# A change to a kernel

A Trainium2 kernel in raw Bass. Each change is traced through the code before it is run; then its result is given, and at the end why.

## The inputs

From the reference program:

~~~python
kernel_name = 'mk_xattn_ffn_d2_seqx_r8_d462a8'
~~~

The reference program's inputs, by name, type and shape:

~~~text
x: float32 [16, 128, 128]
ctx_1024: float32 [16, 128, 128]
L0_xattn_WQ: float32 [128, 128]
L0_xattn_WK: float32 [128, 128]
L0_xattn_WV: float32 [128, 128]
L0_xattn_WO: float32 [128, 128]
L0_xattn_bO: float32 [128]
L0_ffn_rw1: float32 [128, 128]
L0_ffn_rb1: float32 [128]
L0_ffn_rw2: float32 [128, 8]
L0_ffn_rb2: float32 [8]
L0_ffn_ew1: float32 [8, 128, 256]
L0_ffn_eb1: float32 [8, 256]
L0_ffn_ew2: float32 [8, 256, 128]
L0_ffn_eb2: float32 [8, 128]
L1_xattn_Wq: float32 [128, 128]
L1_xattn_bq: float32 [128]
L1_xattn_Wk: float32 [128, 128]
L1_xattn_bk: float32 [128]
L1_xattn_Wv: float32 [128, 128]
L1_xattn_bv: float32 [128]
L1_xattn_Wo: float32 [128, 128]
L1_xattn_bo: float32 [128]
L1_ffn_sim_matrix: float32 [128, 16]
L1_ffn_gates: float32 [16]
L1_ffn_q_proj: float32 [16, 128, 128]
L1_ffn_k_proj: float32 [16, 128, 128]
L1_ffn_v_proj: float32 [16, 128, 128]
L1_ffn_o_proj: float32 [16, 128, 128]
~~~

## The kernel

This version passes the check below. Parts that the changes do not touch are left out, as marked.

~~~python
import concourse.bass as bass
from concourse import mybir
from contextlib import ExitStack
import numpy as np
F32, F32R, BF16, U32 = mybir.dt.float32, mybir.dt.float32r, mybir.dt.bfloat16, mybir.dt.uint32
ALU = mybir.AluOpType
ACT = mybir.ActivationFunctionType
AX = mybir.AxisListType
B, S, D = 16, 128, 128
H, HD = 16, 8
KD = 4
QUADS, PER = 4, 4
SLOTS = 32
NEGMAX = 24
E0, H0 = 8, 256
HC = H0 // 128
E1 = 16
G, GT = 4, 4
GW = GT * S
EPS = 1e-5
TINY = 1e-24
SCALE = HD ** -0.5
SCALE1 = D ** -0.5
def r2(ap):
    return ap.bitcast(F32)
class Core:
    def __init__(self, nc, ctx):
        self.nc, self.ctx, self.phases = nc, ctx, 0
        self.bank = [ctx.enter_context(nc.psum_tensor(f"bank{i}", [128, 512], F32)) for i in range(8)]
        self.rooms, self.ew_place, self.proj_place = ExitStack(), ExitStack(), ExitStack()
        self.x = self.sb("x_res", [128, B, D])
    def sb(self, name, shape, dt=F32):
        return self.ctx.enter_context(self.nc.sbuf_tensor(name, shape, dt))
    def room(self):
        self.rooms.close()
        return lambda *what: self.at(self.rooms, *what)
    def at(self, stack, name, shape, dt=F32):
        return stack.enter_context(self.nc.sbuf_tensor(f"{name}_{self.phases}", shape, dt))
    def sem(self, name):
        one = self.nc.alloc_semaphore(name=name)
        self.sems.append(one)
        return one
    def phase(self, build, a):
        self.sems = []
        self.phases += 1
        PASSED.append(self.sem(f"passed{self.phases}"))
        build(self.nc, self, a)
        self.nc.clear_and_free_semaphores(self.sems)
        self.nc.all_engine_barrier()
def chain(eng, sem):
    count = [0]
    def link(ins):
        count[0] += 1
        ins.then_inc(sem, 1)
        eng.wait_ge(sem, count[0])
    return link
PASSED = []
def stand(eng, sem, value):
    eng.wait_ge(sem, value)
    eng.sem_inc(PASSED[-1], 1)
def setup(nc, k, a):
    sb, sem = k.sb, k.sem
    k.ident = sb("ident", [128, 128])
    k.identr = sb("identr", [128, 128], F32R)
    k.identb = sb("identb", [128, 128], BF16)
    k.mask1 = sb("mask1", [128, S])
    k.mask_qk = sb("mask_qk", [128, PER, S], BF16)
    k.ones = sb("ones", [128, 128])
    k.iota = sb("iota", [128, E1])
    k.sel0 = sb("sel0", [128, E0, 128], F32R)
    k.sel1 = sb("sel1", [128, E1, 128], F32R)
    k.mhalf = sb("mhalf", [128, B])
    k.rope = sb("rope", [128, 2, HD])
    k.wq, k.wkv, k.wo, k.bo = [], [], [], []
    everywhere = lambda name: a[name].partition_broadcast(128)
    loads = [(k.x[:], a["x"]), (k.ident[:], a["c_ident"]), (k.mask1[:], a["c_mask"]),
             (k.iota[:], a["c_iota"]), (k.rope[:], a["c_rope"])]
    for n in range(2):
        k.wq.append(sb(f"wq{n}", [128, 128]))
        k.wkv.append(sb(f"wkv{n}", [128, 256]))
        k.wo.append(sb(f"wo{n}", [128, 128]))
        k.bo.append(sb(f"bo{n}", [128, 128]))
    k.bq = sb("bq", [128, 128])
    k.bkv = sb("bkv", [128, 256])
    k.sim = sb("sim", [128, E1])
    k.gates = sb("gates", [128, E1])
    own = [[(k.wq[n][:], a[f"wqT{n}"]), (k.wkv[n][:, 0:128], a[f"wkT{n}"]), (k.wkv[n][:, 128:256], a[f"wvT{n}"]),
            (k.wo[n][:], a[f"woT{n}"]), (k.bo[n][:], everywhere(f"bo{n}"))] for n in range(2)]
    loads += own[0]
    k.rw1 = sb("rw1", [128, 128])
    k.rb1 = sb("rb1", [128, 1])
    k.rw2 = sb("rw2", [128, E0])
    k.rb2 = sb("rb2", [128, E0])
    k.eb1 = sb("eb1", [128, E0, HC])
    k.eb2 = sb("eb2", [128, D])
    k.sn = sb("sn", [128, E1])
    k.sig = sb("sig", [128, E1])
    k.sq, k.nrm = sb("sim_sq", [128, E1]), sb("sim_nrm", [128, 2, E1])
    k.xn = sb("xn", [128, 2, D])
    k.xnT = sb("xnT", [128, 2, S])
    k.stat = sb("stat", [128, 2, 6])
    k.mv = sb("mv", [128, 2, 2])
    k.rstd = sb("rstd", [128, 2, 1])
    k.on = sb("on", [128, 2, D])
    k.ot = sb("ot", [128, 2, S])
    proj_o = sb("proj_o", [128, E1, 128])
    k.p1 = [k.at(k.proj_place, f"proj{n}", [128, E1, 128]) for n in range(3)] + [proj_o]
    k.ew1 = k.at(k.ew_place, "ew1", [128, E0, H0])
    k.ew2 = k.at(k.ew_place, "ew2", [128, E0, HC, D])
    later = [[(k.rw1[:], a["rw1"]), (k.rb1[:], a["rb1"]), (k.rw2[:], a["rw2"]), (k.rb2[:], everywhere("rb2")),
              (k.ew1[:], a["ew1"]), (k.eb1[:], a["eb1"]), (k.ew2[:], a["ew2"]),
              (k.eb2[0:E0, :], a["eb2"]), (k.eb2[E0:2 * E0, :], a["eb2"]),
              (k.sim[:], a["sim"]), (k.gates[:], everywhere("gates")),
              (k.bq[:], everywhere("bq")), (k.bkv[:, 0:128], everywhere("bk")),
              (k.bkv[:, 128:256], everywhere("bv"))] + own[1],
             [(k.p1[n][:], a[f"proj{n}"]) for n in range(4)]]
    k.weights_in = [nc.alloc_semaphore(name=f"weights_in{n}") for n in range(2)]
    k.weight_loads = [len(group) for group in later]
    attention_room(k)
    s_load, s_pool, s_c, s_z = sem("setup_load"), sem("setup_pool"), sem("setup_dve"), sem("zeroed")
    with nc.Block() as block:
        @block.sync
        def _(sp):
            for dst, src in loads:
                sp.dma_start(dst, src).then_inc(s_load, 16)
            sp.wait_ge(s_load, 16 * len(loads))
            for group, done in zip(later, k.weights_in):
                for dst, src in group:
                    sp.dma_start(dst, src).then_inc(done, 16)
        @block.gpsimd
        def _(pool):
            zero_pads(pool, k, s_z)
            pool.memset(k.ones[:], 1.0).then_inc(s_pool, 1)
            pool.memset(k.mhalf[:], -0.5).then_inc(s_pool, 1)
            pool.wait_ge(s_pool, 2)
        @block.vector
        def _(dve):
            zero_apart(dve, k)
            dve.wait_ge(s_load, 16 * len(loads))
            dve.tensor_copy(k.identr[:], k.ident[:]).then_inc(s_c, 1)
            dve.tensor_copy(k.identb[:], k.ident[:]).then_inc(s_c, 1)
            dve.tensor_copy(k.mask_qk[:], k.mask1[:].unsqueeze(1).broadcast_to([128, PER, S])).then_inc(s_c, 1)
            dve.wait_ge(s_c, 3)
def zero_pads(pool, k, done):
    for n in range(2):
        pool.memset(r2(k.kpad[n][:]), 0.0).then_inc(done, 1)
        pool.memset(r2(k.qpad[n][:]), 0.0).then_inc(done, 1)
        pool.memset(k.vaug[n][:], 0.0).then_inc(done, 1)
    pool.wait_ge(done, 6)
    for n in range(2):
        pool.memset(r2(k.kpad[n][:, :, NEGMAX:NEGMAX + 2]), 1.0).then_inc(done, 1)
        pool.memset(k.vaug[n][:, :, HD], 1.0).then_inc(done, 1)
    pool.wait_ge(done, 10)
def zero_apart(dve, k):
    for n in range(2):
        dve.memset(r2(k.kexp[n][:]), 0.0)
        dve.memset(r2(k.q2exp[n][:]), 0.0)
def attention_room(k):
    sb = k.room()
    k.kpad = [sb(f"kpad{n}", [128, H, SLOTS], F32R) for n in range(2)]
    k.qpad = [sb(f"qpad{n}", [128, H, SLOTS], F32R) for n in range(2)]
    k.kexp = [sb(f"kexp{n}", [128, QUADS, PER, S], F32R) for n in range(2)]
    k.q2exp = [sb(f"q2exp{n}", [128, QUADS, PER, S], F32R) for n in range(2)]
    k.vaug = [sb(f"vaug{n}", [128, H, SLOTS]) for n in range(2)]
    k.ctxc = sb("ctxc", [128, 2, S])
    k.qraw = sb("qraw", [128, 2, D])
    k.kvraw = sb("kvraw", [128, 2, 2 * D])
    k.pve = sb("pve", [128, 2, QUADS * S])
    k.rt = sb("rope_tmp", [128, 2, 2, D])
    k.kd = [sb(f"kd{n}", [128, QUADS, S], F32R) for n in range(KD)]
    k.q1 = [sb(f"q1{n}", [128, QUADS, S], F32R) for n in range(2)]
    k.q2 = [sb(f"q2{n}", [128, QUADS, S], F32R) for n in range(2)]
    k.pt = [sb(f"pt{n}", [128, PER, S]) for n in range(QUADS)]
    k.negm = sb("negm", [128, 2, H])
    k.rden = sb("rden", [128, 2, H])
def ffn_room(k, n):
    k.rooms.close()
    k.ew_place.close()
    if n:
        k.proj_place.close()
        k.p1l = [k.at(k.proj_place, f"proj_low{m}", [128, E1, 128], F32R) for m in range(3)]
    else:
        k.ew1l = k.at(k.ew_place, "ew1_low", [128, E0, H0], F32R)
        k.ew2l = k.at(k.ew_place, "ew2_low", [128, E0, HC, D], F32R)
    sb = k.room()
    k.tn, k.tT = sb("t", [128, B, D]), sb("tT", [128, B, S])
    k.stat16, k.mv16, k.rstd16 = sb("stat16", [128, B, 6]), sb("mv16", [128, B, 2]), sb("rstd16", [128, B])
    k.wT, k.wpad = sb("wT", [128, B * S], F32R), sb("wpad", [128, B, 128], F32R)
    k.lg, k.ex, k.sel, k.tmp, k.best = (sb(s, [128, B, E1]) for s in ("logits", "ex", "chosen", "tmp", "best"))
    k.top, k.rn = sb("top", [128, 3, B]), sb("rn", [128, 2, B])
    k.hs, k.hw = ([sb(f"{s}{m}", [128, GW]) for m in range(2)] for s in ("hs", "hw"))
    k.zh, k.zl = ([sb(f"{s}{m}", [128, GW], F32R) for m in range(4)] for s in ("z_high", "z_low"))
    k.yT = sb("yT", [128, GW])
    if n:
        k.p1h = [sb(f"proj_high{m}", [128, E1, 128], F32R) for m in range(3)]
        k.oT, k.pT, k.vt, k.probs = (sb(s, [128, GW]) for s in ("oT", "probsT", "v_rows", "probs"))
        k.qkv = [sb(f"qkv{m}", [128, GW]) for m in range(3)]
        k.nm4 = sb("nm4", [128, 3 * GT])
    else:
        k.ew1h, k.ew2h = sb("ew1_high", [128, E0, H0], F32R), sb("ew2_high", [128, E0, HC, D], F32R)
        k.th, k.tl = sb("tT_high", [128, B, S], F32R), sb("tT_low", [128, B, S], F32R)
        k.silu = sb("router_silu", [128, G, GW])
def attention(nc, k, a, n):
    rope = n == 1
    if n:
        attention_room(k)
        s_z = k.sem("zeroed_again")
        with nc.Block() as block:
            @block.gpsimd
            def _(pool):
                zero_pads(pool, k, s_z)
            @block.vector
            def _(dve):
                zero_apart(dve, k)
                dve.wait_ge(k.weights_in[0], 16 * k.weight_loads[0])
    ctxT = a["ctxT"]
    IN, TK, TQ, SC, ST, PV = k.bank[0], k.bank[1], k.bank[2], k.bank[3:5], k.bank[5:7], k.bank[7]
    sem = lambda s: k.sem(f"L{n}_{s}")
    (xn_r, kv_r, kvc_r, xt_r, xtc_r, q_r, qc_r, kpad_r, ktr_r, kd_r, qpad_r, qtr_r, q1_r, vaug_r,
     s_r, max_r, slot_r, rez_r, q2tr_r, q2_r, st_r, exp_r, prob_r, pv_r, pvc_r, otr_r, on_r, ot_r, otc_r, op_r,
     res_r, var_r, rstd_r, kspin_r, khi_r, qspin_r, qhi_r, den_r, slot0_r, stat_r, bias_r, bo_r, qbias_r) = map(sem, (
        "xn", "kv", "kv_copied", "xT", "xT_copied", "q", "q_copied", "kpad", "k_turned", "kd",
        "qpad", "q_turned", "q1", "vaug", "scores", "max", "slots", "rezeroed", "q2_turned", "q2",
        "scoresT", "exp", "probs", "pv", "pv_copied", "pv_turned", "o", "oT", "oT_copied", "outproj",
        "residual", "var", "rstd", "k_spun", "k_high", "q_spun", "q_high", "den", "slot0", "stat", "k_bias", "x_bias", "q_bias"))
    kexp_r = [sem(f"kexp{m}") for m in range(2)]
    ctx_in = [sem(f"ctx_in{m}") for m in range(2)]
    q2exp_r = [sem(f"q2exp{m}") for m in range(2)]
    if n:
        prob_r = exp_r
    def early(b, by=2):
        return isinstance(b, int) and b < by
    def steps(eng, step):
        for b in range(-1, KD):
            step(b, b % KD)
        with eng.Fori(1, B // KD - 1) as i:
            for m in range(KD):
                step(i * KD + m, m)
        for b in range(B - KD, B + 2):
            step(b, b % KD)
    def isin(b):
        return not isinstance(b, int) or 0 <= b < B
    with nc.Block() as block:
        @block.sync
        def _(sp):
            def load_ctx(b, par):
                if not early(b):
                    stand(sp, kv_r, b - 1)
                sp.dma_start(k.ctxc[:, par, :], ctxT[:, bass.ds(b * S, S)]).then_inc(ctx_in[par], 16)
            def apart(dst, src, done):
                for j in range(PER):
                    rows = slice(SLOTS * j, SLOTS * (j + 1))
                    sp.dma_start(r2(dst[rows, :, j, :]), r2(src[rows, :, :])).then_inc(done, 16)
            def step(b, m):
                par, p, pp = m % 2, b + 1, 1 - m % 2
                if isin(b + 2):
                    load_ctx(b + 2, par)
                if isin(p):
                    stand(sp, kd_r, p + 1)
                    if not early(p):
                        sp.wait_ge(s_r, QUADS * (p - 1))
                    apart(k.kexp[pp], k.kd[(m + 1) % KD], kexp_r[pp])
                if isin(b):
                    stand(sp, q2_r, b + 1)
                    if not early(b):
                        sp.wait_ge(st_r, QUADS * (b - 1))
                    apart(k.q2exp[par], k.q2[par], q2exp_r[par])
            load_ctx(0, 0)
            steps(sp, step)
        @block.gpsimd
        def _(pool):
            def step(b, m):
                par, p, pp, s = m % 2, b + 1, 1 - m % 2, b - 1
                if isin(p + 1):
                    rstd(pool, k, p + 1, par, var_r, rstd_r)
                if isin(s):
                    stand(pool, q2tr_r, s + 1)
                    pool.memset(r2(k.qpad[pp][:, :, NEGMAX:NEGMAX + 2]), 0.0).then_inc(rez_r, 1)
                if isin(b):
                    if not early(b):
                        stand(pool, pv_r, QUADS * (b - 1))
                    heads = lambda t: t.rearrange("p (h d) -> p h d", d=HD)
                    v = heads(k.kvraw[:, par, D:2 * D])
                    if rope:
                        pool.tensor_tensor(k.vaug[par][:, :, 0:HD], v, heads(k.bkv[:, D:2 * D]), ALU.add).then_inc(vaug_r, 1)
                    else:
                        pool.tensor_copy(k.vaug[par][:, :, 0:HD], v).then_inc(vaug_r, 1)
                    pool.wait_ge(xn_r, b + 1)
                    pool.tensor_tensor(tile_of(k.x, b), tile_of(k.x, b), k.bo[n][:], ALU.add).then_inc(bo_r, 1)
                if isin(p):
                    stand(pool, qc_r, p + 1)
                    if isin(s):
                        stand(pool, rez_r, s + 1)
                    src = k.qraw[:, pp, :]
                    if rope:
                        pool.tensor_tensor(src, src, k.bq[:], ALU.add).then_inc(qbias_r, 1)
                        pool.wait_ge(qbias_r, p + 1)
                        src = spin(pool, k, src, 1, qspin_r, 4 * p)
                    split(pool, k.qpad[pp], src, (0, 1), 2, qhi_r, p, qpad_r)
                if isin(s) and n == 0:
                    for q in range(QUADS):
                        stand(pool, exp_r, QUADS * s + q + 1)
                        pool.affine_select(out=k.pt[q][:], in_=k.pt[q][:], compare_op=ALU.is_ge, fill=0.0, base=0,
                                           pattern=[[0, PER], [1, S]], channel_multiplier=-1).then_inc(prob_r, 1)
            rstd(pool, k, 0, 0, var_r, rstd_r)
            steps(pool, step)
        @block.scalar
        def _(act):
            def exps(s, quads):
                for q in quads:
                    act.wait_ge(st_r, QUADS * s + q + 1)
                    if not early(s, 1):
                        act.wait_ge(pv_r, QUADS * (s - 1) + q + 1)
                    act.activation(k.pt[q][:], ST[q % 2][:], ACT.Exp, scale=SCALE).then_inc(exp_r, 1)
            def step(b, m):
                par, p, pp, s, t = m % 2, b + 1, 1 - m % 2, b - 1, b - 2
                if isin(p):
                    act.wait_ge(kv_r, p + 1)
                    act.wait_ge(xt_r, p + 1)
                    if not early(p):
                        act.wait_ge(kpad_r, 2 * (p - 1))
                        act.wait_ge(vaug_r, p - 1)
                    act.activation(k.kvraw[:, pp, :], IN[:, 0:256], ACT.Copy).then_inc(kvc_r, 1)
                    if not early(p):
                        act.wait_ge(q_r, p - 1)
                    act.activation(k.xnT[:, pp, :], IN[:, 384:512], ACT.Copy).then_inc(xtc_r, 1)
                if isin(t):
                    act.wait_ge(pv_r, QUADS * (t + 1))
                    if not early(t):
                        act.wait_ge(otr_r, t - 1)
                    act.activation(k.pve[:, par, :], PV[:], ACT.Copy).then_inc(pvc_r, 1)
                if isin(p):
                    act.wait_ge(q_r, p + 1)
                    if not early(p):
                        act.wait_ge(qpad_r, 2 * (p - 1))
                    act.activation(k.qraw[:, pp, :], IN[:, 256:384], ACT.Copy).then_inc(qc_r, 1)
                    act.wait_ge(ktr_r, p + 1)
                    if not early(p, KD):
                        act.wait_ge(st_r, QUADS * (p - KD + 1))
                        act.wait_ge(kexp_r[pp], 32 * (p - pp))
                    act.activation(k.kd[(m + 1) % KD][:], TK[:], ACT.Copy).then_inc(kd_r, 1)
                if isin(s):
                    exps(s, (0, 1))
                if isin(t):
                    act.wait_ge(ot_r, t + 1)
                    if not early(t):
                        act.wait_ge(op_r, t - 1)
                    act.activation(k.ot[:, par, :], IN[:, 0:128], ACT.Copy).then_inc(otc_r, 1)
                if isin(s):
                    exps(s, (2, 3))
                if isin(b):
                    act.wait_ge(q2tr_r, b + 1)
                    if not early(b):
                        act.wait_ge(q2exp_r[par], 32 * (b - par))
                    act.activation(k.q2[par][:], TK[:], ACT.Copy).then_inc(q2_r, 1)
                if isin(p):
                    act.wait_ge(qtr_r, p + 1)
                    if not early(p):
                        act.wait_ge(s_r, QUADS * (p - 1))
                    act.activation(k.q1[pp][:], TQ[:], ACT.Copy).then_inc(q1_r, 1)
            steps(act, step)
        @block.vector
        def _(dve):
            def maxima(b, par, quads):
                for q in quads:
                    dve.wait_ge(s_r, QUADS * b + q + 1)
                    dve.tensor_reduce(k.negm[:, par, PER * q:PER * q + PER],
                                      SC[q % 2][:].rearrange("p (h s) -> p h s", s=S), AX.X, ALU.max,
                                      negate=True).then_inc(max_r, 1)
            def step(b, m):
                par, p, pp, t = m % 2, b + 1, 1 - m % 2, b - 2
                if isin(p + 1):
                    moments(dve, k, p + 1, par, stat_r, var_r)
                if isin(p):
                    if not early(p):
                        dve.wait_ge(ktr_r, p - 1)
                    dve.wait_ge(kvc_r, p + 1)
                    src = k.kvraw[:, pp, 0:D]
                    if rope:
                        dve.tensor_tensor(src, src, k.bkv[:, 0:D], ALU.add).then_inc(bias_r, 1)
                        dve.wait_ge(bias_r, p + 1)
                        src = spin(dve, k, src, 0, kspin_r, 4 * p)
                    split(dve, k.kpad[pp], src, (0, 2), 1, khi_r, p, kpad_r)
                if isin(b):
                    maxima(b, par, (0, 1))
                if isin(t):
                    dve.wait_ge(otr_r, t + 1)
                    pv = TQ[:].rearrange("p (h d) -> p h d", d=SLOTS)
                    dve.reciprocal(k.rden[:, par, :], pv[:, :, HD]).then_inc(den_r, 1)
                    dve.wait_ge(den_r, t + 1)
                    if not early(t):
                        dve.wait_ge(ot_r, t - 1)
                    dve.tensor_tensor(k.on[:, par, :].rearrange("p (h d) -> p h d", d=HD), pv[:, :, 0:HD],
                                      k.rden[:, par, :].unsqueeze(2).broadcast_to([128, H, HD]), ALU.mult).then_inc(on_r, 1)
                if isin(b):
                    maxima(b, par, (2, 3))
                    dve.wait_ge(max_r, QUADS * (b + 1))
                    dve.wait_ge(qtr_r, b + 1)
                    slot = k.qpad[par][:, :, NEGMAX:NEGMAX + 2]
                    dve.tensor_copy(slot[:, :, 0], k.negm[:, par, :]).then_inc(slot0_r, 1)
                    dve.wait_ge(slot0_r, b + 1)
                    dve.tensor_tensor(slot[:, :, 1], k.negm[:, par, :], r2(slot[:, :, 0]), ALU.subtract)\
                       .then_inc(slot_r, 1)
                if isin(p + 1):
                    normed(dve, k, p + 1, par, k.xn[:, par, :], rstd_r, xn_r, xt_r, b + 1)
                if isin(t):
                    dve.wait_ge(op_r, t + 1)
                    dve.wait_ge(bo_r, t + 1)
                    xt = tile_of(k.x, t)
                    dve.tensor_tensor(xt, IN[:, 128:256], xt, ALU.add).then_inc(res_r, 1)
            norm(dve, k, 0, 0, k.xn[:, 0, :], stat_r, var_r, rstd_r, xn_r, None, 0)
            steps(dve, step)
        @block.tensor
        def _(pe):
            def step(b, m):
                par, p, pp, s, t = m % 2, b + 1, 1 - m % 2, b - 1, b - 2
                def pass1(quads):
                    for q in quads:
                        if not early(QUADS * b + q):
                            pe.wait_ge(max_r, QUADS * b + q - 1)
                        if n == 0:
                            pe.matmul(SC[q % 2][:], k.identb[:], k.mask_qk[:], start=True, stop=False,
                                      skip_group_check=True)
                        pe.matmul(SC[q % 2][:], k.q1[par][:, q, :], k.kexp[par][:, q, :, :], start=n == 1,
                                  stop=True, skip_group_check=n == 0).then_inc(s_r, 1)
                def pass2(quads):
                    for q in quads:
                        if not early(QUADS * s + q):
                            pe.wait_ge(exp_r, QUADS * s + q - 1)
                        pe.matmul(ST[q % 2][:], k.kd[(m - 1) % KD][:, q, :], k.q2exp[pp][:, q, :, :], start=True,
                                  stop=True).then_inc(st_r, 1)
                if isin(p):
# ... lines 433 to 440 left out
                if isin(t):
                    pe.wait_ge(vaug_r, t + 1)
                    if not early(t, 1):
                        pe.wait_ge(pvc_r, t)
                    for q in range(QUADS):
                        pe.wait_ge(prob_r, QUADS * t + q + 1)
                        for j in range(PER):
                            mm = pe.matmul(PV[SLOTS * j:SLOTS * (j + 1), q * S:q * S + S],
                                           k.vaug[par][:, PER * q + j, :], k.pt[q][:, j, :], start=True, stop=True)
                        mm.then_inc(pv_r, 1)
                if isin(b):
# ... lines 452 to 458 left out
                if isin(t):
                    pe.wait_ge(pvc_r, t + 1)
                    if isin(b):
                        pe.wait_ge(q1_r, b + 1)
                    for q in range(QUADS):
                        mm = pe.transpose(TQ[:, q * S:q * S + S], k.pve[:, par, q * S:q * S + S], k.ident[:])
                    mm.then_inc(otr_r, 1)
# ... lines 466 to 474 left out
                    pass2((0, 1))
                if isin(t):
                    pe.wait_ge(on_r, t + 1)
                    if isin(p):
                        pe.wait_ge(qc_r, p + 1)
                    elif not early(t, 1):
                        pe.wait_ge(res_r, t)
                    pe.transpose(IN[:, 0:128], k.on[:, par, :], k.ident[:]).then_inc(ot_r, 1)
                if isin(s):
                    pass2((2, 3))
                if isin(t):
                    pe.wait_ge(otc_r, t + 1)
                    pe.matmul(IN[:, 128:256], k.ot[:, par, :], k.wo[n][:], start=True, stop=True).then_inc(op_r, 1)
                if isin(b):
                    pe.wait_ge(slot_r, b + 1)
                    if isin(p):
                        pe.wait_ge(kd_r, p + 1)
                    elif isin(s):
                        pe.wait_ge(q2_r, s + 1)
                    turn(pe, TK, k.qpad[par], k.identr, q2tr_r)
                if isin(p):
                    pe.wait_ge(qpad_r, 2 * (p + 1))
                    if isin(t):
                        pe.wait_ge(on_r, t + 1)
                    turn(pe, TQ, k.qpad[pp], k.identr, qtr_r)
            steps(pe, step)
def turn(pe, bank, pad, identr, done):
    for q in range(QUADS):
        mm = pe.matmul(bank[:, q * S:q * S + S], pad[:, PER * q:PER * q + PER, :], identr[:], start=True, stop=True)
    mm.then_inc(done, 1)
def split(eng, pad, src, hi, lo, first, count, done):
    s3 = src.rearrange("p (h d) -> p h d", d=HD)
    at = lambda n: pad[:, :, n * HD:n * HD + HD]
    eng.tensor_copy(at(hi[0]), s3).then_inc(first, 1)
    stand(eng, first, count + 1)
    eng.tensor_copy(at(hi[1]), r2(at(hi[0]))).then_inc(done, 1)
    eng.tensor_tensor(at(lo), s3, r2(at(hi[0])), ALU.subtract).then_inc(done, 1)
def spin(eng, k, src, which, sem, count):
    t1, t2 = k.rt[:, which, 0, :], k.rt[:, which, 1, :]
    v = lambda x: x.rearrange("p (h d) -> p h d", d=HD)
    half = HD // 2
    cos = k.rope[:, 0:1, :].broadcast_to([128, H, HD])
    sin = k.rope[:, 1:2, :]
    eng.tensor_tensor(v(t1), v(src), cos, ALU.mult).then_inc(sem, 1)
    eng.tensor_tensor(v(t2)[:, :, 0:half], v(src)[:, :, half:HD], sin[:, :, 0:half].broadcast_to([128, H, half]),
                      ALU.mult).then_inc(sem, 1)
    eng.tensor_tensor(v(t2)[:, :, half:HD], v(src)[:, :, 0:half], sin[:, :, half:HD].broadcast_to([128, H, half]),
                      ALU.mult).then_inc(sem, 1)
    eng.wait_ge(sem, count + 3)
    eng.tensor_tensor(t1, t1, t2, ALU.add).then_inc(sem, 1)
    stand(eng, sem, count + 4)
    return t1
def tile_of(t, b):
    return t[:, b, :] if isinstance(b, int) else t[:, bass.ds(b, 1), :].rearrange("p a d -> p (a d)")
def rstd(pool, k, b, par, var_r, rstd_r):
    stand(pool, var_r, b + 1)
    pool.tensor_scalar(k.rstd[:, par, :], k.mv[:, par, 1:2], EPS, None, ALU.add).then_inc(rstd_r, 1)
    pool.wait_ge(rstd_r, 2 * b + 1)
    pool.tensor_tensor(k.rstd[:, par, :], k.rstd[:, par, :], k.mhalf[:, 0:1], ALU.pow).then_inc(rstd_r, 1)
def moments(dve, k, b, par, stat_r, var_r):
    dve.bn_stats(k.stat[:, par, :], tile_of(k.x, b)).then_inc(stat_r, 1)
    stand(dve, stat_r, b + 1)
    dve.bn_aggr(k.mv[:, par, :], k.stat[:, par, :]).then_inc(var_r, 1)
def normed(dve, k, b, par, out, rstd_r, xn_r, used, used_at):
    dve.wait_ge(rstd_r, 2 * (b + 1))
    if used is not None and not (isinstance(b, int) and b < 2):
        dve.wait_ge(used, used_at)
    dve.tensor_scalar(out, tile_of(k.x, b), k.mv[:, par, 0:1], k.rstd[:, par, :],
                      ALU.subtract, ALU.mult).then_inc(xn_r, 1)
def norm(dve, k, b, par, out, stat_r, var_r, rstd_r, xn_r, used, used_at):
    moments(dve, k, b, par, stat_r, var_r)
    normed(dve, k, b, par, out, rstd_r, xn_r, used, used_at)
def after(eng, sem, value):
    if not (isinstance(value, int) and value <= 0):
        eng.wait_ge(sem, value)
def halves(k, n):
    return list(zip(k.p1[0:3], k.p1h, k.p1l)) if n else [(k.ew1, k.ew1h, k.ew1l), (k.ew2, k.ew2h, k.ew2l)]
def route(nc, k, n):
# ... lines 553 to 559 left out
    E = E1 if n else E0
    TR, HR, LG = k.bank[0:4], k.bank[4:6], k.bank[6]
    group = lambda t, g: t[:, g * GT:(g + 1) * GT, :]
    flat = lambda t: t.rearrange("p t s -> p (t s)")
    wide = lambda x: x.unsqueeze(2).broadcast_to([128, B, E])
    lg = k.lg[:, :, 0:E]
    ex, sel, tmp, best = k.ex[:, :, 0:E], k.sel[:, :, 0:E], k.tmp[:, :, 0:E], k.best[:, :, 0:E]
    weights = halves(k, n)
    with nc.Block() as block:
        @block.gpsimd
        def _(pool):
            link = chain(pool, pchain_r)
            pool.memset(r2(k.wpad[:]), 0.0).then_inc(pad_r, 1)
            rows = lambda first: k.ident[:, first:first + E].unsqueeze(2).broadcast_to([128, E, 128])
            pool.wait_ge(pad_r, 1)
            SEL = k.sel1 if n else k.sel0
            pool.tensor_tensor(SEL[:], rows(0), rows(E), ALU.add).then_inc(sel_r, 1)
            pool.wait_ge(sel_r, 1)
            pool.wait_ge(mv_r, B)
            var = k.mv16[:, :, 1]
            link(pool.tensor_scalar(k.rstd16[:], var, EPS, None, ALU.add))
            pool.tensor_tensor(k.rstd16[:], k.rstd16[:], k.mhalf[:], ALU.pow).then_inc(rstd_r, 1)
            pool.wait_ge(rstd_r, 1)
            if n:
                r = k.rn[:, 0, :]
                link(pool.tensor_tensor(r, k.rstd16[:], k.rstd16[:], ALU.mult))
                link(pool.tensor_tensor(r, r, var, ALU.mult))
                link(pool.tensor_scalar(r, r, float(D), TINY, ALU.mult, ALU.max))
                pool.tensor_tensor(r, r, k.mhalf[:], ALU.pow).then_inc(rn_r, 1)
                pool.wait_ge(n2c_r, 1)
                link(pool.tensor_tensor(k.nrm[:, 1, :], k.nrm[:, 0, :], k.mhalf[:, 0:E1], ALU.pow))
                pool.tensor_tensor(k.sn[:], k.sim[:], k.nrm[:, 1, :], ALU.mult).then_inc(sn_r, 1)
            for g in range(G):
                if n == 0:
                    pool.wait_ge(t_r, GT * (g + 1))
                    pool.tensor_tensor(group(k.x, g), group(k.x, g), group(k.tn, g), ALU.add).then_inc(kept_r, 1)
            for i, (whole, high, low) in enumerate(weights):
                pool.wait_ge(high_r, i + 1)
                pool.tensor_tensor(low[:], whole[:], r2(high[:]), ALU.subtract).then_inc(low_r, 1)
            if n == 0:
                for g in range(G):
                    pool.wait_ge(th_r, g + 1)
                    pool.tensor_tensor(group(k.tl, g), group(k.tT, g), r2(group(k.th, g)), ALU.subtract).then_inc(tl_r, 1)
        @block.vector
        def _(dve):
            if n:
                dve.wait_ge(k.weights_in[0], 16 * k.weight_loads[0])
                dve.tensor_tensor(k.sq[:], k.sim[:], k.sim[:], ALU.mult).then_inc(sq_r, 1)
            for b in range(B):
                dve.bn_stats(k.stat16[:, b, :], k.x[:, b, :]).then_inc(stat_r, 1)
            for b in range(B):
                dve.wait_ge(stat_r, b + 1)
                dve.bn_aggr(k.mv16[:, b, :], k.stat16[:, b, :]).then_inc(mv_r, 1)
            dve.wait_ge(mv_r, B)
            dve.wait_ge(rstd_r, 1)
            for b in range(B):
                dve.tensor_scalar(k.tn[:, b, :], k.x[:, b, :], k.mv16[:, b, 0:1], k.rstd16[:, b:b + 1],
                                  ALU.subtract, ALU.mult).then_inc(t_r, 1)
            link = chain(dve, chain_r)
            if n:
                dve.wait_ge(n2_r, 1)
                dve.tensor_scalar(k.nrm[:, 0, :], LG[:, 0:E1], TINY, None, ALU.max).then_inc(n2c_r, 1)
                dve.wait_ge(gate_r, 1)
                link(dve.tensor_scalar(k.sig[:], k.sig[:], 1.0, None, ALU.add))
                link(dve.reciprocal(k.sig[:], k.sig[:]))
            dve.wait_ge(lg_r, B)
            raw = LG[:, 0:B * E].rearrange("p (b e) -> p b e", e=E)
            if n:
                dve.wait_ge(rn_r, 1)
                link(dve.tensor_tensor(lg, raw, wide(k.rn[:, 0, :]), ALU.mult))
                link(dve.tensor_tensor(lg, lg, k.sig[:].unsqueeze(1).broadcast_to([128, B, E]), ALU.subtract))
            else:
                link(dve.tensor_tensor(lg, raw, k.rb2[:].unsqueeze(1).broadcast_to([128, B, E]), ALU.add))
            back = k.iota[:, 0:E].unsqueeze(1).broadcast_to([128, B, E])
            top = k.top[:, 0, :]
            link(dve.tensor_reduce(top, lg, AX.X, ALU.max))
            best_of = lg
            for place in range(2):
                at, first = k.top[:, place, :], k.top[:, 2, :]
                if place:
                    link(dve.scalar_tensor_tensor(best, sel, -3e38, lg, ALU.mult, ALU.add))
                    link(dve.tensor_reduce(at, best, AX.X, ALU.max))
                    best_of = best
                link(dve.tensor_tensor(tmp, best_of, wide(at), ALU.is_equal))
                link(dve.tensor_tensor(tmp, tmp, back, ALU.mult))
                link(dve.tensor_reduce(first, tmp, AX.X, ALU.max))
                link(dve.tensor_tensor(tmp if place else sel, back, wide(first), ALU.is_equal))
            link(dve.tensor_tensor(sel, sel, tmp, ALU.add))
            if n:
# ... lines 649 to 654 left out
                top = k.rn[:, 1, :]
            dve.tensor_tensor(ex, lg, wide(top), ALU.subtract).then_inc(for_exp, 1)
            dve.wait_ge(exped, 1)
            link(dve.tensor_tensor(ex, ex, sel, ALU.mult))
# ... lines 659 to 662 left out
            link(dve.tensor_copy(k.wpad[:, :, 0:E], ex))
            dve.tensor_tensor(k.wpad[:, :, E:2 * E], ex, r2(k.wpad[:, :, 0:E]), ALU.subtract).then_inc(wpad_r, 1)
            for g in range(1, G, 2):
                dve.wait_ge(turned, g + 1)
                dve.tensor_copy(k.wT[:, g * GW:(g + 1) * GW], TR[g][:]).then_inc(out_r, 1)
        @block.scalar
        def _(act):
            act.wait_ge(k.weights_in[n], 16 * k.weight_loads[n])
            for whole, high, _ in weights:
                act.activation(high[:], whole[:], ACT.Copy).then_inc(high_r, 1)
            if n:
                act.wait_ge(sq_r, 1)
                act.activation(k.sig[:], k.gates[:], ACT.Exp, scale=-1.0).then_inc(gate_r, 1)
            for g in range(G):
                act.wait_ge(tt_r, GT * (g + 1))
                act.activation(flat(group(k.tT, g)), TR[g][:], ACT.Copy).then_inc(ttc_r, 1)
            if n == 0:
                for g in range(G):
                    act.wait_ge(hr_r, g + 1)
                    act.activation(k.silu[:, g, :], HR[g % 2][:], ACT.Silu, bias=k.rb1[:]).then_inc(hrc_r, 1)
                for g in range(G):
                    act.activation(flat(group(k.th, g)), TR[g][:], ACT.Copy).then_inc(th_r, 1)
            act.wait_ge(for_exp, 1)
            act.activation(ex, ex, ACT.Exp).then_inc(exped, 1)
            for g in range(0, G, 2):
                act.wait_ge(turned, g + 1)
                act.activation(k.wT[:, g * GW:(g + 1) * GW], TR[g][:], ACT.Copy).then_inc(out_r, 1)
        @block.tensor
        def _(pe):
            def logits(g):
                for t in range(GT):
                    b = g * GT + t
                    rows = k.silu[:, g, t * S:(t + 1) * S] if n == 0 else k.tT[:, b, :]
                    pe.wait_ge(hrc_r if n == 0 else ttc_r, g + 1)
                    if n:
                        pe.wait_ge(sn_r, 1)
                    pe.matmul(LG[:, b * E:(b + 1) * E], rows, k.sn[:] if n else k.rw2[:], start=True, stop=True)\
                      .then_inc(lg_r, 1)
            if n:
                pe.wait_ge(sq_r, 1)
                pe.matmul(LG[:, 0:E1], k.ones[:], k.sq[:], start=True, stop=True).then_inc(n2_r, 1)
            for g in range(G):
                for t in range(GT):
                    b = g * GT + t
                    pe.wait_ge(t_r, b + 1)
                    pe.transpose(TR[g][:, t * S:t * S + S], k.tn[:, b, :], k.ident[:]).then_inc(tt_r, 1)
            for g in range(G):
                if n == 0:
                    pe.wait_ge(ttc_r, g + 1)
                    after(pe, hrc_r, g - 1)
                    pe.matmul(HR[g % 2][:], k.rw1[:], flat(group(k.tT, g)), start=True, stop=True).then_inc(hr_r, 1)
                if g:
                    logits(g - 1)
            logits(G - 1)
            pe.wait_ge(wpad_r, 1)
            if n == 0:
                pe.wait_ge(th_r, G)
            for g in range(G):
                for t in range(GT):
                    mm = pe.matmul(TR[g][:, t * S:t * S + S], k.wpad[:, g * GT + t, :], k.identr[:],
                                   start=True, stop=True)
                mm.then_inc(turned, 1)
ATTEND_PE, ATTEND_DVE, ATTEND_ACT = (3, 9, 12), (6, 10, 14), (6, 8, 11)
OUT_PE, OUT_AT, ADD_AT = 1, 1, 2
def three(pe, out, w, x, first, last):
    (wh, wl), (xh, xl) = w, x
    pe.matmul(out, wh, xh, start=first, stop=False)
    pe.matmul(out, wl, xh, start=False, stop=False)
    return pe.matmul(out, wh, xl, start=False, stop=last)
def experts0(nc, k):
    sem = lambda s: k.sem(f"X0_{s}")
    WB, U, Y, T = k.bank[0:2], k.bank[2:4], k.bank[4], k.bank[5]
    wb_r, u_r, silu_r, hw_r, high_r, low_r, down_r, y_r, yc_r, yt_r, res_r = map(sem, (
        "wB", "up", "silu", "weighted", "high", "low", "down", "y", "y_copied", "yT", "residual"))
    N = E0 * HC
    LAG, Z = 4, 4
    def groups(eng, body):
        body(0)
        with eng.Fori(1, G) as g:
            body(g)
        body(G)
    with nc.Block() as block:
        def low(eng, v):
            eng.tensor_tensor(k.zl[v % Z][:], k.hw[v % 2][:], r2(k.zh[v % Z][:]), ALU.subtract).then_inc(low_r, 1)
        @block.gpsimd
        def _(pool):
            with pool.Fori(0, G) as g:
                for v in range(N):
                    u = g * N + v
                    pool.wait_ge(high_r, u + 1)
                    low(pool, v)
        @block.vector
        def _(dve):
            def body(g):
                for v in range(N):
                    u = g * N + v
                    if v == LAG + 4 and not (isinstance(g, int) and g == 0):
                        dve.wait_ge(yt_r, g)
                        xg = k.x[:, bass.ds((g - 1) * GT, GT), :]
                        dve.tensor_tensor(xg, T[:].rearrange("p (t d) -> p t d", d=D), xg, ALU.add).then_inc(res_r, 1)
                    if isinstance(g, int) and g == G:
                        continue
                    e, c = v // HC, v % HC
                    if c == 0:
                        after(dve, wb_r, g * E0 + e + 1)
                    after(dve, silu_r, u + 1)
                    after(dve, low_r, u - 1)
                    dve.tensor_tensor(k.hw[c][:], k.hs[c][:], WB[e % 2][:], ALU.mult).then_inc(hw_r, 1)
            groups(dve, body)
        @block.scalar
        def _(act):
            def body(g):
                def high(u, v):
                    if isinstance(g, int) and u < 0:
                        return
                    act.wait_ge(hw_r, u + 1)
                    after(act, down_r, u + 1 - Z)
                    act.activation(k.zh[v % Z][:], k.hw[v % 2][:], ACT.Copy).then_inc(high_r, 1)
                for v in range(N):
                    u = g * N + v
                    if v == LAG and not (isinstance(g, int) and g == 0):
                        act.wait_ge(y_r, g)
                        act.activation(k.yT[:], Y[:], ACT.Copy).then_inc(yc_r, 1)
                    if not (isinstance(g, int) and g == G):
                        e, c = v // HC, v % HC
                        after(act, u_r, u + 1)
                        after(act, hw_r, u - 1)
                        act.activation(k.hs[c][:], U[c][:], ACT.Silu, bias=k.eb1[:, e, c:c + 1]).then_inc(silu_r, 1)
                    if not (isinstance(g, int) and g == G and v):
                        high(u - 1, (v - 1) % N)
            groups(act, body)
        @block.tensor
        def _(pe):
            def body(g):
                first, end = isinstance(g, int) and g == 0, isinstance(g, int) and g == G
                def down(v, u):
                    e, c = v // HC, v % HC
                    if v == 0:
                        if not first:
                            stand(pe, yc_r, g)
                        pe.matmul(Y[:], k.eb2[0:2 * E0, :], r2(k.wT[0:2 * E0, bass.ds(g * GW, GW)]), start=True, stop=False)
                    pe.wait_ge(low_r, u + 1)
                    three(pe, Y[:], (k.ew2h[:, e, c, :], k.ew2l[:, e, c, :]), (k.zh[v % Z][:], k.zl[v % Z][:]),
                          False, v == N - 1).then_inc(down_r, 1)
                for v in range(N):
                    u = g * N + v
                    e, c = v // HC, v % HC
                    if not end:
                        if c == 0:
                            after(pe, hw_r, u - 2)
                            pe.matmul(WB[e % 2][:], k.sel0[:, e, :], k.wT[:, bass.ds(g * GW, GW)], start=True,
                                      stop=True).then_inc(wb_r, 1)
                        after(pe, silu_r, u - 1)
                        at = slice(c * 128, (c + 1) * 128)
                        three(pe, U[c][:], (k.ew1h[:, e, at], k.ew1l[:, e, at]),
                              (k.th[:, bass.ds(g * GT, GT), :], k.tl[:, bass.ds(g * GT, GT), :]), True, True)\
                            .then_inc(u_r, 1)
                    if v < LAG and not first:
                        down(N - LAG + v, u - LAG)
                        if v == LAG - 1:
                            pe.wait_ge(down_r, g * N)
                            pe.sem_inc(y_r, 1)
                    if v >= LAG and not end:
                        down(v - LAG, u - LAG)
                    if v == LAG + 2 and not first:
                        pe.wait_ge(yc_r, g)
                        after(pe, res_r, g - 1)
                        for t in range(GT):
                            mm = pe.transpose(T[:, t * S:t * S + S], k.yT[:, t * S:t * S + S], k.ident[:])
                        mm.then_inc(yt_r, 1)
            groups(pe, body)
def experts1(nc, k, a):
    sem = lambda s: k.sem(f"X1_{s}")
    QKV, WB, A, M, O = k.bank[0:3], k.bank[3:5], k.bank[5], k.bank[6], k.bank[7]
# ... lines 837 to 841 left out
    N, Z = E1, 4
    with nc.Block() as block:
        @block.sync
        def _(sp):
            with sp.Fori(0, G) as g:
                stand(sp, put_r, g + 1)
                sp.dma_start(a["out"][:, bass.ds(g * GT, GT), :], k.x[:, bass.ds(g * GT, GT), :]).then_inc(sent_r, 16)
            sp.wait_ge(sent_r, 16 * G)
        @block.gpsimd
        def _(pool):
            with pool.Fori(0, G) as g:
                for e in range(N):
                    pool.wait_ge(high_r, g * N + e + 1)
                    pool.tensor_tensor(k.zl[e % Z][:], k.hw[e % 2][:], r2(k.zh[e % Z][:]), ALU.subtract).then_inc(low_r, 1)
        @block.vector
        def _(dve):
            def add(g):
                dve.wait_ge(out_r, g + 1)
                xg = k.x[:, bass.ds(g * GT, GT), :]
                dve.tensor_tensor(xg, A[:].rearrange("p (t d) -> p t d", d=D), xg, ALU.add).then_inc(put_r, 1)
            def attend(g, stage):
                if stage == 0:
                    dve.wait_ge(s_r, g + 1)
                    dve.tensor_reduce(k.nm4[:, 0:GT], A[:].rearrange("p (t s) -> p t s", s=S), AX.X, ALU.max,
                                      negate=True).then_inc(max_r, 1)
                    dve.wait_ge(max_r, g + 1)
                    dve.tensor_scalar(k.nm4[:, 0:GT], k.nm4[:, 0:GT], SCALE1, None, ALU.mult).then_inc(nms_r, 1)
                if stage == 1:
                    dve.wait_ge(exp_r, GT * (g + 1))
                    dve.reciprocal(k.nm4[:, 2 * GT:3 * GT], k.nm4[:, GT:2 * GT]).then_inc(sum_r, 1)
                    dve.wait_ge(sum_r, g + 1)
                    p3 = k.probs[:].rearrange("p (t s) -> p t s", s=S)
                    dve.tensor_tensor(p3, p3, k.nm4[:, 2 * GT:3 * GT].unsqueeze(2).broadcast_to([128, GT, S]), ALU.mult)\
                       .then_inc(p_r, 1)
                if stage == 2:
                    dve.wait_ge(o_r, g + 1)
                    dve.tensor_copy(k.oT[:], A[:]).then_inc(oc_r, 1)
            def body(g):
                for e in range(N):
                    if g != G:
                        v = g * N + e
                        dve.wait_ge(wb_r, v + 1)
                        after(dve, low_r, v - 1)
                        src = k.tT[:, bass.ds(g * GT, GT), :].rearrange("p t s -> p (t s)")
                        dve.tensor_tensor(k.hw[e % 2][:], src, WB[e % 2][:], ALU.mult).then_inc(z_r, 1)
                    if g != 0:
                        if e == ADD_AT and g != 1:
                            add(g - 2)
                        if e in ATTEND_DVE:
                            attend(g - 1, ATTEND_DVE.index(e))
                if g == 0:
                    return
                dve.wait_ge(oc_r, g)
                for e in range(N):
                    v = (g - 1) * N + e
                    dve.wait_ge(owb_r, v + 1)
                    after(dve, oused_r, v - 1)
                    dve.tensor_tensor(k.hs[e % 2][:], k.oT[:], WB[e % 2][:], ALU.mult).then_inc(oz_r, 1)
            for g in range(G + 1):
                body(g)
            add(G - 1)
        @block.scalar
        def _(act):
            def attend(g, stage):
                if stage == 0:
                    act.wait_ge(vn_r, g + 1)
                    act.activation(k.vt[:], M[:], ACT.Copy).then_inc(vnc_r, 1)
                if stage == 1:
                    act.wait_ge(nms_r, g + 1)
                    for t in range(GT):
                        act.activation(k.probs[:, t * S:t * S + S], A[:, t * S:t * S + S], ACT.Exp, scale=SCALE1,
                                       bias=k.nm4[:, t:t + 1], accum_out=k.nm4[:, GT + t:GT + t + 1]).then_inc(exp_r, 1)
                if stage == 2:
                    act.wait_ge(pt_r, g + 1)
                    act.activation(k.pT[:], M[:], ACT.Copy).then_inc(ptc_r, 1)
            def out(g):
                act.wait_ge(oT_r, g + 1)
                act.activation(k.yT[:], O[:], ACT.Copy).then_inc(oTc_r, 1)
            def body(g):
                for e in range(N):
                    if g != G:
                        v = g * N + e
                        act.wait_ge(z_r, v + 1)
                        after(act, used_r, v + 1 - Z)
                        act.activation(k.zh[e % Z][:], k.hw[e % 2][:], ACT.Copy).then_inc(high_r, 1)
                    if g != 0:
                        if e == OUT_AT and g != 1:
                            out(g - 2)
                        if e in ATTEND_ACT:
                            attend(g - 1, ATTEND_ACT.index(e))
                if g != G:
                    act.wait_ge(qkv_r, g + 1)
                    after(act, o_r, g)
                    for n in range(3):
                        act.activation(k.qkv[n][:], QKV[n][:], ACT.Copy).then_inc(qkvc_r, 1)
            for g in range(G + 1):
                body(g)
            out(G - 1)
        @block.tensor
        def _(pe):
            tile = lambda x, t: x[:, t * S:t * S + S]
            def weights(bank, e, g, done):
                pe.matmul(bank[:], k.sel1[:, e, :], k.wT[:, bass.ds(g * GW, GW)], start=True, stop=True).then_inc(done, 1)
            def qkv_weights(g, e):
                if e >= 2 or g < 2:
                    after(pe, z_r, g * N + e - 1)
                weights(WB[e % 2], e, g, wb_r)
# ... lines 949 to 969 left out
            def out(g):
                pe.wait_ge(oTc_r, g + 1)
                for t in range(GT):
                    mm = pe.transpose(tile(A, t), tile(k.yT, t), k.ident[:])
                mm.then_inc(out_r, 1)
            def body(g):
                def o_weights(e):
                    if e >= 2:
                        pe.wait_ge(oz_r, (g - 1) * N + e - 1)
                    elif g != G:
                        pe.wait_ge(z_r, g * N + N - 1 + e)
                    else:
                        pe.wait_ge(oz_r, (g - 1) * N - 1 + e)
                    weights(WB[e % 2], e, g - 1, owb_r)
# ... lines 984 to 1029 left out
def store(nc, k, a):
    s_out = k.sem("out")
    with nc.Block() as block:
        @block.sync
        def _(sp):
            for done, count in zip(k.weights_in, k.weight_loads):
                sp.wait_ge(done, 16 * count)
            sp.dma_start(a["out"], k.x[:]).then_inc(s_out, 16)
            sp.wait_ge(s_out, 16)
STAGES = [[lambda nc, k, a: attention(nc, k, a, 0)],
# ... lines 1040 to 1042 left out
PHASES = sum(STAGES, [])
def program(nc, a):
    with ExitStack() as ctx:
        k = Core(nc, ctx)
        k.phase(setup, a)
        for p in PHASES:
            k.phase(p, a)
        if PHASES[-1] is not STAGES[-1][-1]:
            k.phase(store, a)
        for place in (k.rooms, k.ew_place, k.proj_place):
            place.close()
def host(inputs):
# ... lines 1055 to 1072 left out
    o["c_iota"] = np.tile(E1 - np.arange(E1, dtype=np.float32), (128, 1))
# ... lines 1074 to 1079 left out
def kernel(**inputs):
    import concourse.bacc as bacc
    from concourse.bass_utils import run_bass_kernel_spmd
    nc = bacc.Bacc("TRN2", target_bir_lowering=False, num_devices=1)
    arrays = host(inputs)
    a = {n: nc.dram_tensor(f"in_{n}", v.shape, mybir.dt.from_np(v.dtype), kind="ExternalInput").ap()
         for n, v in arrays.items()}
    a["out"] = nc.dram_tensor("out_y", (S, B, D), F32, kind="ExternalOutput").ap()
    program(nc, a)
    r = run_bass_kernel_spmd(nc, [{f"in_{n}": v for n, v in arrays.items()}], core_ids=[0])
    return r.results[0]["out_y"].transpose(1, 0, 2)
~~~

## The check

Each version is built for the chip and then run in the instruction-level simulator with its race detector on. The run must end, and the outputs must be finite and agree with the reference within bounds. A version can fail by a data race, a semaphore race, a deadlock, NaN or inf, wrong values, a read of memory that it has not written, or a refusal by the build. The simulator fills memory that was never written with NaN and refuses most reads of bytes that still belong to an earlier tile.

## Change 1, to the kernel above

~~~diff
--- before.py
+++ after.py
@@ -70,6 +70,7 @@
     k.sel0 = sb("sel0", [128, E0, 128], F32R)
     k.sel1 = sb("sel1", [128, E1, 128], F32R)
     k.mhalf = sb("mhalf", [128, B])
+    k.zero = sb("zero", [128, QUADS])
     k.rope = sb("rope", [128, 2, HD])
     k.wq, k.wkv, k.wo, k.bo = [], [], [], []
     everywhere = lambda name: a[name].partition_broadcast(128)
@@ -132,10 +133,11 @@
             zero_pads(pool, k, s_z)
             pool.memset(k.ones[:], 1.0).then_inc(s_pool, 1)
             pool.memset(k.mhalf[:], -0.5).then_inc(s_pool, 1)
-            pool.wait_ge(s_pool, 2)
+            pool.memset(k.zero[:], 0.0).then_inc(s_pool, 1)
+            pool.wait_ge(s_pool, 3)
         @block.vector
         def _(dve):
-            zero_apart(dve, k)
+            zero_apart(dve, k.kexp + k.q2exp)
             dve.wait_ge(s_load, 16 * len(loads))
             dve.tensor_copy(k.identr[:], k.ident[:]).then_inc(s_c, 1)
             dve.tensor_copy(k.identb[:], k.ident[:]).then_inc(s_c, 1)
@@ -151,10 +153,9 @@
         pool.memset(r2(k.kpad[n][:, :, NEGMAX:NEGMAX + 2]), 1.0).then_inc(done, 1)
         pool.memset(k.vaug[n][:, :, HD], 1.0).then_inc(done, 1)
     pool.wait_ge(done, 10)
-def zero_apart(dve, k):
-    for n in range(2):
-        dve.memset(r2(k.kexp[n][:]), 0.0)
-        dve.memset(r2(k.q2exp[n][:]), 0.0)
+def zero_apart(dve, which):
+    for apart in which:
+        dve.memset(r2(apart[:]), 0.0)
 def attention_room(k):
     sb = k.room()
     k.kpad = [sb(f"kpad{n}", [128, H, SLOTS], F32R) for n in range(2)]
@@ -211,8 +212,12 @@
                 zero_pads(pool, k, s_z)
             @block.vector
             def _(dve):
-                zero_apart(dve, k)
+                zero_apart(dve, k.kexp)
                 dve.wait_ge(k.weights_in[0], 16 * k.weight_loads[0])
+            @block.scalar
+            def _(act):
+                for apart in k.q2exp:
+                    act.activation(apart[:], k.zero[:].unsqueeze(2).broadcast_to([128, QUADS, PER * S]), ACT.Copy)
     ctxT = a["ctxT"]
     IN, TK, TQ, SC, ST, PV = k.bank[0], k.bank[1], k.bank[2], k.bank[3:5], k.bank[5:7], k.bank[7]
     sem = lambda s: k.sem(f"L{n}_{s}")
@@ -505,10 +510,10 @@
 def split(eng, pad, src, hi, lo, first, count, done):
     s3 = src.rearrange("p (h d) -> p h d", d=HD)
     at = lambda n: pad[:, :, n * HD:n * HD + HD]
-    eng.tensor_copy(at(hi[0]), s3).then_inc(first, 1)
+    slots = pad[:].rearrange("p h (s d) -> p h s d", d=HD)[:, :, hi[0]:hi[1] + 1:hi[1] - hi[0], :]
+    eng.tensor_copy(slots, s3.unsqueeze(2).broadcast_to([128, H, 2, HD])).then_inc(first, 1)
     stand(eng, first, count + 1)
-    eng.tensor_copy(at(hi[1]), r2(at(hi[0]))).then_inc(done, 1)
-    eng.tensor_tensor(at(lo), s3, r2(at(hi[0])), ALU.subtract).then_inc(done, 1)
+    eng.tensor_tensor(at(lo), s3, r2(at(hi[0])), ALU.subtract).then_inc(done, 2)
 def spin(eng, k, src, which, sem, count):
     t1, t2 = k.rt[:, which, 0, :], k.rt[:, which, 1, :]
     v = lambda x: x.rearrange("p (h d) -> p h d", d=HD)
@@ -604,6 +609,10 @@
         def _(dve):
             if n:
                 dve.wait_ge(k.weights_in[0], 16 * k.weight_loads[0])
+            @block.scalar
+            def _(act):
+                for apart in k.q2exp:
+                    act.activation(apart[:], k.zero[:].unsqueeze(2).broadcast_to([128, QUADS, PER * S]), ACT.Copy)
                 dve.tensor_tensor(k.sq[:], k.sim[:], k.sim[:], ALU.mult).then_inc(sq_r, 1)
             for b in range(B):
                 dve.bn_stats(k.stat16[:, b, :], k.x[:, b, :]).then_inc(stat_r, 1)
~~~

### Trace

1. The hunks in order.
- Hunk 1, `setup`: adds the SBUF tensor `k.zero`, shape [128, 4], fp32.
- Hunk 2, `setup`: GpSimd memsets `k.zero`, and the `s_pool` wait goes from 2 to 3. VectorE calls `zero_apart` with `k.kexp + k.q2exp`.
- Hunk 3: `zero_apart` takes a list of tensors.
- Hunk 4, `attention` with n = 1: VectorE zeroes only `k.kexp`. A new ScalarE section copies a broadcast of `k.zero` into both `k.q2exp`.
- Hunk 5, `split`: one copy writes both high slots. The second copy is gone, and the subtract increments `done` (`kpad_r`, `qpad_r`) by 2.
- Hunk 6, `route`, vector section: inserts a nested `@block.scalar` section that writes `k.q2exp`, between `if n:` and the `k.sq` line (`sq_r`).

2. Hunks 1 to 3. Is `k.zero` written before it is read? `pool.memset(k.zero[:], 0.0).then_inc(s_pool, 1)` is the third increment of `s_pool`, and `pool.wait_ge(s_pool, 3)` matches it. `phase` ends in `all_engine_barrier()`, so the reads in later phases follow the write. The tensor comes from `sb`, on `k.ctx`, and lives for the whole program. It adds 16 bytes a partition. `k.kexp + k.q2exp` is four tensors, the same four memsets as before in a new order. Sound.

3. Hunk 4. The output `apart[:]` is [128, 4, 4, 128], 2048 elements a partition. The input is [128, 4, 512], also 2048 elements, in a different rank. The Trainium skill does not say whether the builder accepts operands whose ranks differ, so a refusal here is possible but not shown. The activation carries no `then_inc`, and the removed VectorE memsets carried none either. The next access to `k.q2exp` is the DMA `apart(k.q2exp[par], k.q2[par], q2exp_r[par])`, behind `stand(sp, q2_r, b + 1)`. `q2_r` is raised by a later ScalarE activation, and the two accesses sit in separate blocks. `attention_room(k)` has just made `k.q2exp` anew, so the tensors are live. No fault is established here.

4. Hunk 5, indices. `SLOTS` = 32 and `HD` = 8 give s = 4 slots.
- Keys: `hi = (0, 2)` gives the slice `0:3:2`, slots 0 and 2. `lo = 1` is columns 8 to 15.
- Queries: `hi = (0, 1)` gives `0:2:1`, slots 0 and 1. `lo = 2` is columns 16 to 23.
Both shapes are [128, 16, 2, 8] on each side. Slot 3, holding `NEGMAX` = 24, is not touched. The old second copy moved already rounded values; the new copy rounds the same source twice, with equal results.

5. Hunk 5, counts. `done` rose by 1 + 1 per call and now rises by 2 once. For p = 0 it reaches 2, for p = 7 it reaches 16, for p = 15 it reaches 32. `pe.wait_ge(qpad_r, 2 * (p + 1))` and `act.wait_ge(kpad_r, 2 * (p - 1))` ask for even values only, which are met as before. The tensor engine's wait on `kpad_r` is in left-out lines. Is the second high slot complete when `done` rises? It is written by the copy that raises `first`, and `stand(eng, first, count + 1)` lies between that copy and the subtract. That wait closes it, on GpSimd as well. The Trainium skill, "Trainium Kernel Development and Optimization", says compute semaphores increment by 1. An increment of 2 on one compute instruction departs from that, which adds a possible refusal at build.

6. Hunk 6, indentation. `@block.scalar` and `def _(act):` stand at the level of `if n:`, outside it, so the section is defined for n = 0 and n = 1. The line `dve.tensor_tensor(k.sq[:], k.sim[:], k.sim[:], ALU.mult).then_inc(sq_r, 1)` keeps its indentation, which is that of `for apart in k.q2exp:`. It has left `if n:` and is now the last statement of the ScalarE function, still naming `dve`. The context lines match those of hunk 4, so this is hunk 4's text inserted a second time.

7. What does `k.q2exp` name inside `route`? It is set only in `attention_room`, through `sb = k.room()`, onto `k.rooms`. `route` calls `halves(k, n)`, which reads `k.ew1h` and `k.ew1l`, and uses `k.wpad`, `k.tn`. Those exist only after `ffn_room`, whose first line is `k.rooms.close()`. So by the time `route` is traced, both `q2exp` tensors are released. The call of `ffn_room` is in left-out lines, but `route` cannot run without it. The new activations write 2 × 8192 bytes a partition through handles whose allocation has ended, in a region that the tensors of `ffn_room` can occupy.

8. Block structure. The new section opens a ScalarE body while the VectorE body of the same block is being written. `route` already has its own `@block.scalar` section further down, so the block has two for one engine. The nested one also emits a VectorE instruction. The Trainium skill does not say how a block treats this. Three irregularities meet at trace time, in the first `route`: a released tensor as output, a nested engine section, and a foreign engine's instruction inside it.

9. If the build let it through, what would run for n = 0?
- ScalarE writes zeros with no `wait_ge` before and no `then_inc` after. Meanwhile `pool.memset(r2(k.wpad[:]), 0.0)`, the `bn_stats` into `k.stat16` and the writes of `k.tn` run on other engines. Wherever the old `q2exp` bytes overlap these tensors, nothing orders the accesses. The addresses cannot be formed from the printed lines.
- The `k.sq` multiply is now traced for n = 0 too, without the `weights_in[0]` wait, which stays under `if n:`. `k.sim` is loaded in `later[0]`. In attention 0 VectorE never waits on `weights_in[0]`; the printed wait there is also under `if n:`. So the traced read of `k.sim` has no wait of VectorE on `weights_in[0]` before it.
The run would then fail by a race or by an access to released memory.

10. For n = 1, `sq_r` still gets one increment if VectorE runs the multiply in the nested function; only then can `act.wait_ge(sq_r, 1)` and `pe.wait_ge(sq_r, 1)` be met. If the later `@block.scalar` replaced the nested one, the multiply would be lost and both waits would stand for ever, a hang in the second `route`.

11. Weighing. Hunks 1 to 3 close, and hunk 5's ordering closes. Hunk 6 is faulty under every treatment: it writes tensors released by `k.rooms.close()`, from a section nested in another engine's section. The build comes before any schedule, and it meets the rank mismatch of step 3, the increment of 2 in step 5 and the released handles of steps 7 and 8. A refusal therefore ranks first. A data race in the first `route` ranks second, and a hang on `sq_r` third. The forecast is that the build refuses the kernel.

Verdict before the run: the build refuses it (chance of passing: 4 in 100).

### Result

The version failed with a data race.

~~~text
RaceCondition: Single-core race (core 0)
WRITE(q2exp0_1) without proper synchronization with prior op WRITE(wpad_3) which is Pool instruction #195, but this WRITE is only synchronized with Pool instructions through #194.
Prior Instruction I-3065 :  PL Memset out=[dt.float32@wpad_3_set:[[2048, 128], [1, 2048]]] mode=Const constant=0  update:S[R0_wpad_zero]++1
Current Instruction I-3098 : ACT Activation out=[dt.float32r@q2exp0_1_set:[[2048, 128], [1, 2048]]] in=[dt.float32@zero_set:[[4, 128], [1, 4], [0, 512]], 0, 1, 0] func=ActivationFunctionType.Copy 
~~~

## Trying a fix

Steps 7 and 9 found this: I-3098 is the nested ScalarE copy in `route`, writing `q2exp0_1`, released since phase 1, over `wpad_3`. Its write knows Pool only through #194; I-3065, the wpad memset, is #195. The nested section must go and `k.sq` return under `if n:`.

~~~diff
--- before.py
+++ after.py
@@ -610,8 +610,4 @@
             if n:
                 dve.wait_ge(k.weights_in[0], 16 * k.weight_loads[0])
-            @block.scalar
-            def _(act):
-                for apart in k.q2exp:
-                    act.activation(apart[:], k.zero[:].unsqueeze(2).broadcast_to([128, QUADS, PER * S]), ACT.Copy)
                 dve.tensor_tensor(k.sq[:], k.sim[:], k.sim[:], ALU.mult).then_inc(sq_r, 1)
             for b in range(B):
~~~

No instruction in `route` names `k.q2exp` any more, and the `k.sq` multiply again follows its `weights_in[0]` wait, only for n = 1. The intended zeroing in attention 1 stays, before the DMAs that wait on `q2_r`. The build took the broadcast copy and the increment of 2, and the run passed attention 0 with the new `split`. What remains is attention 1, whose ScalarE zeroing has not yet run; that risk is small. Chance of passing: 90 in 100.

The patched version passed the check.

The pass bears out that the stray section in `route` was the fault, and shows the check accepting the ScalarE zeroing in `attention`, which stays; the patched version was not run on a chip. It is a cure and gives up nothing of the change. "released since phase 1" is false: `q2exp0_1` was allocated in phase 1 and used in attention 0, and `k.rooms.close()` in `ffn_room` released it before `wpad_3` was allocated.

## Why change 1 failed

The rule is from the Trainium skill, "Trainium Architecture — The Big Picture": engines are ordered only by semaphores. Before the change, the memset of `k.wpad` needed no wait on ScalarE, since no other engine wrote those bytes at that point.

The reported pair writes zeros on both sides, so alone it changes no value on a chip. The same activations also put zeros over released bytes that other `ffn_room` tensors may occupy; the addresses are not printed, so harm there is unclear.

The trace in hindsight. Steps 7 and 9 reached the cause and named the `wpad` memset. Step 11 ranked it second: "A refusal therefore ranks first." It stacked three unverified refusals (rank mismatch, increment of 2, released handle in a nested section). The build accepted all of them.

The printed code did show unwaited writes over bytes given back by `k.rooms.close()`; `Core.at` holds no guard against a stale handle. That fault should have led.

Step 3's rank mismatch and step 5's `then_inc(done, 2)` both stand in the patched version, which passed; the skill page still says 1, and the chip is not run. Step 10's replacement did not occur: I-3098 was emitted. Step 9's unwaited read of `k.sim` for n = 0 was not reported and is absent from the patched version.

To carry over. When a raw Bass diff inserts the same lines in a second function, check whether the tensors they name are still allocated there; a write through a handle released by `k.rooms.close()` can land on tensors allocated later. Unordered, it races with their accesses; ordered by a wait, it can still overwrite their data. Rank such an unordered access above a build refusal that no printed line or skill page establishes.
